# A change to a kernel

A Trainium2 kernel in Tile for eight cores. Each change is traced through the code before it is run; then its result is given, and at the end why.

## The inputs

From the reference program:

~~~python
kernel_name = 'mk_xattn_seq_d1_seqx_r8_5d478d'
_drawn_inputs = setup_float32
def setup_float32(seed: int=0):
    np.random.seed(seed)
    _w = jnp.asarray
    def _rec_inputs():
        import jax
        import jax.numpy as jnp
        _rk = jax.random.key(0)
        x = -0.0002928 + 1 * jax.random.normal(jax.random.fold_in(_rk, 1), (1, 1024, 128), jnp.float32)
        _lenS = 1024 - jax.random.randint(jax.random.fold_in(_rk, 7), (1,), 0, max(1, 1024 // 4) + 1, jnp.int32)
        _lenS2 = 6404 - jax.random.randint(jax.random.fold_in(_rk, 8), (1,), 0, max(1, 6404 // 4) + 1, jnp.int32)
        _ctx_1024P = jax.random.normal(jax.random.fold_in(_rk, 11), (1, 16, 128), jnp.float32)
        _ctx_1024c = jax.random.dirichlet(jax.random.fold_in(_rk, 511), 0.3 * jnp.ones((16,), jnp.float32), (1, 6404))
        _ctx_1024t = jnp.einsum('bsk,bkd->bsd', _ctx_1024c, _ctx_1024P)
        _ctx_1024t = _ctx_1024t * jax.lax.rsqrt(jnp.mean(jnp.square(_ctx_1024t)) + 1e-12) * 0.953939
        ctx_1024 = -1.39393e-06 + 0.999914 * (_ctx_1024t + 0.3 * jax.random.normal(jax.random.fold_in(_rk, 611), (1, 6404, 128), jnp.float32))
        return (x, ctx_1024)
    x, ctx_1024 = _rec_inputs()
    def _L0_xattn_setup():
        import jax, jax.numpy as jnp
        import numpy as np
        N_HEADS, D_MODEL, D_K, D_V = (16, 128, 64, 64)
        B, S = (2, 256)
        key = jax.random.key(0)
        k = jax.random.split(key, 7)
        s = 1.0 / np.sqrt(D_MODEL)
        return {'input_Q': jax.random.normal(k[0], (B, S, D_MODEL), jnp.float32), 'input_K': jax.random.normal(k[1], (B, S, D_MODEL), jnp.float32), 'input_V': jax.random.normal(k[2], (B, S, D_MODEL), jnp.float32), 'W_Q': jax.random.normal(k[3], (D_MODEL, N_HEADS * D_K), jnp.float32) * s, 'W_K': jax.random.normal(k[4], (D_MODEL, N_HEADS * D_K), jnp.float32) * s, 'W_V': jax.random.normal(k[5], (D_MODEL, N_HEADS * D_V), jnp.float32) * s, 'W_O': jax.random.normal(k[6], (N_HEADS * D_V, D_MODEL), jnp.float32) * s}
    _L0_xattn_all = _L0_xattn_setup()
    _L0_xattn_in = {k: v for k, v in _L0_xattn_all.items() if k in ('W_Q', 'W_K', 'W_V', 'W_O')}
    del _L0_xattn_all
    return {'x': x, 'ctx_1024': ctx_1024, 'L0_xattn_W_Q': _L0_xattn_in['W_Q'], 'L0_xattn_W_K': _L0_xattn_in['W_K'], 'L0_xattn_W_V': _L0_xattn_in['W_V'], 'L0_xattn_W_O': _L0_xattn_in['W_O']}
def setup_float32(seed=0):
    import zlib
    import numpy as np
    out = dict(_drawn_inputs(seed))
    spreads = {}
    factors = {}
    for name, (base, spread) in spreads.items():
        noise = np.random.default_rng([zlib.crc32(name.encode()), seed]).standard_normal(out[name].shape)
        drawn = base * np.exp(spread * noise) if base else spread * noise
        out[name] = jnp.asarray(drawn.astype(out[name].dtype))
    for name, factor in factors.items():
        out[name] = (out[name] * factor).astype(out[name].dtype)
    return out
def setup_inputs():
    return {k: jnp.asarray(v).astype(jnp.bfloat16) for k, v in setup_float32(0).items()}
~~~

## The kernel

This version passes the check below. Lines that stand in the diff are not repeated here, as marked.

~~~python
import contextlib
import concourse.bass as bass
import concourse.tile as tile
from concourse import mybir
from concourse.masks import make_identity
BF = mybir.dt.bfloat16
F32 = mybir.dt.float32
I32 = mybir.dt.int32
AF = mybir.ActivationFunctionType
ALU = mybir.AluOpType
ET = mybir.EngineType
NQ, D, NK = 1024, 128, 6404
NT = 50
NREM = NK - NT * 128
NJ = 8
CORES = [list(range(8))]
CHUNKS = [4] * 12 + [2]
STARTS = [sum(CHUNKS[:i]) for i in range(len(CHUNKS))]
QBS = [256, 256, 256, 128, 128]
NB = len(QBS)
FLAG_B = 2
SAFE_SCORE = 64.0
BOUND_LIMIT = (8.0 * SAFE_SCORE) ** 2
QOFF = [sum(QBS[:i]) for i in range(NB)]
def input_shard_spec():
    ax = ("core_a", "core_b", "hbm")
    return {
        "L0_xattn_W_Q": (None, ax),
        "L0_xattn_W_K": (None, ax),
        "L0_xattn_W_V": (None, ax),
        "L0_xattn_W_O": (ax, None),
    }
def where(t):
# ... lines 34 to 41 stand in the diff
    x_d = ins["x"][0]
    c_d = ins["ctx_1024"][0]
    out_d = outs[0][0]
    x_v = x_d.rearrange("(j p) d -> p j d", j=NJ)
    o_v = out_d.rearrange("(j p) d -> p j d", j=NJ)
    with contextlib.ExitStack() as es:
        cp = es.enter_context(tc.sbuf_pool(name="const", bufs=1))
# ... lines 49 to 55 stand in the diff
        wq = cp.tile([128, 128], BF, name="wq")
        wk = cp.tile([128, 128], BF, name="wk")
        wv = cp.tile([128, 128], BF, name="wv")
        wo = cp.tile([128, 128], BF, name="wo")
        x_sb = cp.tile([128, NJ, 128], BF, name="x_sb")
        xT0 = cp.tile([128, 256], BF, name="xT0")
        xT1 = cp.tile([128, 768], BF, name="xT1")
        qT0 = cp.tile([128, 256], BF, name="qT0")
        qT1 = cp.tile([128, 768], BF, name="qT1")
        ctail = cp.tile([128, 16], BF, name="ctail")
        cT_t = [cp.tile([128, n, 128], BF, name=f"cT{i}") for i, n in enumerate(CHUNKS)]
        kT_t = [cp.tile([128, n, 128], BF, name=f"kT{i}") for i, n in enumerate(CHUNKS)]
        v_t = [cp.tile([128, n, 2, 65], BF, name=f"v{i}") for i, n in enumerate(CHUNKS)]
        warm = cp.tile([128, 1], F32, name="warm")
        wsrc = cp.tile([128, 512], BF, name="wsrc")
        zk = cp.tile([128, 184], BF, name="zk")
        crep = cp.tile([128, 32, NREM], BF, name="crep")
        vrep = cp.tile([64, 2, 65], BF, name="vrep")
        vmask = cp.tile([64, 16], BF, name="vmask")
        vl = cp.tile([64, 8, 2, 65], BF, name="vl")
        pl = cp.tile([64, 128], BF, name="pl")
# ... lines 77 to 82 stand in the diff
        qsq = cp.tile([128, 1024], BF, name="qsq")
        mxs = cp.tile([128, 6], F32, name="mxs")
        bnd = cp.tile([128, 2], F32, name="bnd")
        bad = cp.tile([128, 1], I32, name="bad")
        def q_ap(b):
            return qT0[:] if b == 0 else qT1[:, QOFF[b] - 256:QOFF[b] - 256 + QBS[b]]
        nc.scalar.dma_start(out=wq[:], in_=ins["L0_xattn_W_Q"][:, :])
# ... lines 90 to 97 stand in the diff
            for _ in range(n):
                nc.tensor.matmul(hp[:, 0:cols], wsrc[:, 0:128], wsrc[:, 0:cols], start=True, stop=True)
        heat(6)
        def load_c(i):
            n, s = CHUNKS[i], STARTS[i]
            cf = cT_t[i][:].rearrange("p t k -> p (t k)")
            nc.sync.dma_start_transpose(out=cf, in_=c_d[s * 128:(s + n) * 128, :])
        nc.sync.dma_start_transpose(out=xT0[:], in_=x_d[0:256, :])
        for i in range(3):
            load_c(i)
        nc.sync.dma_start_transpose(out=xT1[:], in_=x_d[256:1024, :])
        for i in range(3, len(CHUNKS)):
            load_c(i)
        nc.sync.dma_start_transpose(out=ctail[:], in_=c_d[NK - 16:NK, :])
        nc.sync.dma_start(out=wo[:], in_=ins["L0_xattn_W_O"][:, :])
        nc.sync.dma_start(out=x_sb[:], in_=x_v)
        for i, n in enumerate(CHUNKS):
            nc.gpsimd.memset(v_t[i][:, :, :, 64:65], 1.0)
# ... lines 116 to 121 stand in the diff
        nc.gpsimd.memset(vrep[:, :, 64:65], 1.0)
        nc.gpsimd.memset(vmask[:], 1.0)
        nc.gpsimd.affine_select(out=vmask[:], in_=vmask[:], pattern=[[-4, 16]], base=0,
                                channel_multiplier=1, compare_op=ALU.is_ge, fill=0.0)
# ... lines 126 to 158 stand in the diff
            sq = ep.tile([128, 512], BF, tag="sq", name="sq")
            nc.vector.tensor_tensor(sq[:, 0:n * 128], kf, kf, ALU.mult)
            if n > 2:
                nc.vector.tensor_tensor(sq[:, 0:256], sq[:, 0:256], sq[:, 256:512], ALU.add)
            nc.vector.tensor_tensor(ksum[:, i * 128:(i + 1) * 128], sq[:, 0:128], sq[:, 128:256], ALU.add)
        def rest_norms():
            o = len(CHUNKS) * 128
            nc.gpsimd.tensor_tensor(ksum[:, o:o + 8], zk[:, 56:64], zk[:, 56:64], ALU.mult)
            nc.gpsimd.tensor_tensor(qsq[:, 0:256], qT0[:], qT0[:], ALU.mult)
            nc.gpsimd.tensor_tensor(qsq[:, 256:1024], qT1[:], qT1[:], ALU.mult)
        def norm_max(k):
            if k < 4:
                src = ksum[:, k * 418:(k + 1) * 418]
# ... lines 172 to 178 stand in the diff
            nc.vector.reduce_max(bnd[:, 0:1], mxs[:, 0:4], axis=mybir.AxisListType.X)
            nc.vector.reduce_max(bnd[:, 1:2], mxs[:, 4:6], axis=mybir.AxisListType.X)
            nc.vector.tensor_tensor(bnd[:, 0:1], bnd[:, 0:1], bnd[:, 1:2], ALU.mult)
# ... lines 182 to 234 stand in the diff
        def av_rem(b, acc):
            nq = QBS[b] // 128
            for h in range(2):
                for qt in range(nq):
                    j = QOFF[b] // 128 + qt
                    nc.tensor.matmul(acc[0][:, h * nq + qt, :], pl[:], vl[:, j, h, :],
                                     start=False, stop=True, skip_group_check=True)
# ... lines 242 to 251 stand in the diff
            nc.vector.tensor_tensor(cx[:].rearrange("p q h d -> p h q d"),
                                    tot[:, :, 0:64].rearrange("p (h q) d -> p h q d", h=2),
                                    rl[:].rearrange("p (h q) o -> p h q o", h=2).to_broadcast([128, 2, nq, 64]),
                                    ALU.mult)
            st8[b]["cx"] = cx
# ... lines 257 to 263 stand in the diff
            nc.vector.tensor_copy(cxT[:], tp[:])
# ... lines 265 to 277 stand in the diff
                    tc.collective(replica_groups=CORES, shared_outs=[r[:] for r in rbuf], sems=NB))
            cc = coll["cc"]
# ... lines 280 to 300 stand in the diff
                nc.vector.bn_stats(st[:, q, :], yp[:, q, :])
            for q in range(nq):
                nc.vector.bn_aggr(mv[:, q, :], st[:, q, :])
# ... lines 304 to 321 stand in the diff
                                        ALU.subtract, ALU.mult)
            nc.sync.dma_start(out=o_v[:, j0:j0 + nq, :], in_=o[:])
        def slow_path():
            ssend = cp.tile([128, NJ * 128], BF, name="ssend")
            srecv = cp.tile([128, 8, NJ * 128], BF, name="srecv")
            nch = len(CHUNKS)
            qall = cp.tile([128, NQ], BF, name="qall")
            nc.vector.tensor_copy(qall[:, 0:256], qT0[:])
            nc.vector.tensor_copy(qall[:, 256:1024], qT1[:])
            with tc.For_i(0, NJ, 1) as j:
                qs = ep.tile([128, 128], BF, tag="qs", name="qs")
                nc.vector.tensor_copy(qs[:], qall[:, bass.ds(j * 128, 128)])
                cx = ep.tile([128, 128], BF, tag="cx", name="scx")
                for h in range(2):
                    hr = slice(h * 64, h * 64 + 64)
                    q = qs[hr, :]
                    krem = zk[hr, 56 + 4 * h:60 + 4 * h]
                    def score(c):
                        sp = pp.tile([128, 512], F32, tag="s", name="ssp")
                        if c < nch:
                            w = CHUNKS[c] * 128
                            k = kT_t[c][hr, :, :].rearrange("p t k -> p (t k)")
                        else:
                            w, k = NREM, krem
                        nc.tensor.matmul(sp[:, 0:w], q, k, start=True, stop=True)
                        return sp, w
                    mx = ep.tile([128, nch + 1], F32, tag="smx", name="smx")
                    for c in range(nch + 1):
                        sp, w = score(c)
                        nc.vector.reduce_max(mx[:, c:c + 1], sp[:, 0:w], axis=mybir.AxisListType.X)
                    nb = ep.tile([128, 1], F32, tag="snb", name="snb")
                    nc.vector.reduce_max(nb[:], mx[:], axis=mybir.AxisListType.X)
                    nc.vector.tensor_scalar(nb[:], nb[:], -0.125, None, ALU.mult)
                    acc = pa.tile([128, 65], F32, tag="acc0", name="sacc")
                    for c in range(nch + 1):
# ... lines 357 to 363 stand in the diff
                            for t in range(n):
                                nc.tensor.transpose(tp[:, t, :], p[:, t * 128:(t + 1) * 128], ident[:])
                            nc.vector.tensor_copy(pT[:, 0:n, :], tp[:, 0:n, :])
                            for t in range(n):
                                nc.tensor.matmul(acc[:], pT[:, t, :], v_t[c][:, t, h, :],
                                                 start=(c == 0 and t == 0), stop=False)
                        else:
                            nc.tensor.transpose(tp[0:NREM, 0, :], p[:, 0:NREM], ident[:])
                            nc.vector.tensor_copy(pT[0:NREM, 0, :], tp[0:NREM, 0, :])
                            nc.tensor.matmul(acc[:], pT[0:NREM, 0, :], vrep[0:NREM, h, :], start=False, stop=True)
# ... lines 374 to 385 stand in the diff
                inc = cc.remote_dma_broadcast_einops(srecv[:], ssend[:], remote_sem=recv,
# ... lines 387 to 408 stand in the diff
            first, last = ts[0] == 0, ts[-1] == NT - 1
# ... lines 410 to 464 stand in the diff
            slow_path()
~~~

## The check

Each version is built for the chip and then run in the instruction-level simulator with its race detector on. The run must end, and the outputs must be finite and agree with the reference within bounds. A version can fail by a data race, a semaphore race, a deadlock, NaN or inf, wrong values, a read of memory that it has not written, or a refusal by the build. The simulator fills memory that was never written with NaN and refuses most reads of bytes that still belong to an earlier tile. Tile gives a tile its slot at its first write; tiles of one tag take their slots in the order in which the code first writes them, while other ready work may be reordered; a deadlock over slots is found when the kernel is built.

## Change 1, to the kernel above

~~~diff
--- before.py
+++ after.py
@@ -34,8 +34,24 @@
     for i in range(len(CHUNKS) - 1, -1, -1):
         if t >= STARTS[i]:
             return i, t - STARTS[i]
+def group_len(b):
+    return 2 if b == 0 else 768 // QBS[b]
+def places(b, n):
+    w = QBS[b]
+    if n * w < 768:
+        return [[(h, a * w) for h in range(2)] for a in range(n)]
+    d = 256 // w
+    used, out = [0, 0, 0], []
+    for a in range(n):
+        row = []
+        for h in range(2):
+            k = ((0, 0, 1), (1, 2, 2))[h][a // d]
+            row.append((k, used[k]))
+            used[k] += w
+        out.append(row)
+    return out
 def groups_of(b):
-    n = 512 // QBS[b]
+    n = group_len(b)
     return [list(range(g, min(g + n, NT))) for g in range(0, NT, n)]
 def kernel(tc: tile.TileContext, ins: dict, outs: list) -> None:
     nc = tc.nc
@@ -49,7 +65,6 @@
         wp = es.enter_context(tc.sbuf_pool(name="work", bufs=4))
         ep = es.enter_context(tc.sbuf_pool(name="ep", bufs=2))
         pp = es.enter_context(tc.psum_pool(name="ps", bufs=2))
-        pm = es.enter_context(tc.psum_pool(name="pm", bufs=1))
         pa = es.enter_context(tc.psum_pool(name="pacc", bufs=1))
         es.enter_context(tc.manual_schedule(engines={ET.PE, ET.Activation, ET.DVE, ET.SP}))
         ident = cp.tile([128, 128], BF, name="ident")
@@ -77,6 +92,9 @@
         wid = [QBS[b] + (2 if b == FLAG_B else 0) for b in range(NB)]
         rbuf = [cp.tile([128, 8, wid[b]], BF, name=f"rbuf{b}") for b in range(NB)]
         sbuf = [cp.tile([128, wid[b]], BF, name=f"sbuf{b}") for b in range(NB)]
+        woc = cp.tile([128, 128], BF, name="woc")
+        xc = cp.tile([128, 2, 128], BF, name="xc")
+        eps = cp.tile([128, 1], F32, name="eps")
         bo = cp.tile([128, 128], BF, name="bo")
         ones = cp.tile([128, 128], BF, name="ones")
         ksum = cp.tile([128, len(CHUNKS) * 128 + 8], BF, name="ksum")
@@ -90,8 +108,8 @@
         nc.scalar.dma_start(out=wk[:], in_=ins["L0_xattn_W_K"][:, :])
         nc.scalar.dma_start(out=wv[:], in_=ins["L0_xattn_W_V"][:, :])
         nc.vector.memset(wsrc[:], 0.0)
-        nc.vector.memset(warm[:], 0.0)
-        nc.scalar.activation(warm[:], warm[:], AF.Exp)
+        nc.vector.memset(warm[:], 1.0)
+        nc.scalar.activation(warm[:], warm[:], AF.Ln)
         hp0 = pa.tile([128, 512], F32, tag="acc1", name="hp0")
         def heat(n, cols=512, hp=None):
             hp = hp0 if hp is None else hp
@@ -116,6 +134,7 @@
         make_identity(nc, ident[:])
         nc.gpsimd.memset(zk[:], 0.0)
         nc.gpsimd.memset(ones[:], 1.0)
+        nc.gpsimd.memset(eps[:], 1e-5)
         nc.gpsimd.memset(bo[:], 0.0)
         nc.gpsimd.memset(bo[0:64, 0:64], 1.0)
         nc.gpsimd.memset(bo[64:128, 64:128], 1.0)
@@ -126,33 +145,38 @@
         nc.gpsimd.affine_select(out=vmask[:], in_=vmask[:], pattern=[[4, 16]], base=3,
                                 channel_multiplier=-1, compare_op=ALU.is_ge, fill=0.0)
         nc.gpsimd.tensor_copy(crep[:], ctail[:, 16 - NREM:16].unsqueeze(1).to_broadcast([128, 32, NREM]))
-        def q_first():
-            qp = pm.tile([128, 256], F32, tag="k", name="qp0")
-            nc.tensor.matmul(qp[:], wq[:], xT0[:], start=True, stop=True)
-            nc.vector.tensor_copy(qT0[:], qp[:])
-        def q_rest():
-            for tag, lo, hi in (("k", 0, 512), ("v", 512, 768)):
-                qp = pm.tile([128, hi - lo], F32, tag=tag, name="qp1")
-                nc.tensor.matmul(qp[:], wq[:], xT1[:, lo:hi], start=True, stop=True)
-                nc.vector.tensor_copy(qT1[:, lo:hi], qp[:])
-        def k_part(i, lo=0, hi=None, eng="dve"):
+        sps = {}
+        def spare(m):
+            return sps[m][:, 2, :]
+        def score_tile(m):
+            sps[m] = pp.tile([128, 3, 512], F32, tag="s", name="sp")
+        def misc(b, name):
+            return pa.tile([128, 512], F32, tag=f"acc{b % 2}", name=name)
+        def q_first(t):
+            nc.tensor.matmul(t[:, 0:256], wq[:], xT0[:], start=True, stop=True)
+            nc.vector.tensor_copy(qT0[:], t[:, 0:256])
+        def q_rest(ta, tb):
+            for t, lo, hi in ((ta, 0, 512), (tb, 512, 768)):
+                nc.tensor.matmul(t[:, 0:hi - lo], wq[:], xT1[:, lo:hi], start=True, stop=True)
+                nc.vector.tensor_copy(qT1[:, lo:hi], t[:, 0:hi - lo])
+        def k_part(sp, i, lo=0, hi=None, eng="dve"):
             hi = CHUNKS[i] if hi is None else hi
-            kp = pm.tile([128, hi - lo, 128], F32, tag="k", name="kp")
-            nc.tensor.matmul(kp[:].rearrange("p t k -> p (t k)"), wk[:],
-                             cT_t[i][:, lo:hi, :].rearrange("p t k -> p (t k)"), start=True, stop=True)
+            kp = sp[:, 0:(hi - lo) * 128]
+            nc.tensor.matmul(kp, wk[:], cT_t[i][:, lo:hi, :].rearrange("p t k -> p (t k)"), start=True, stop=True)
+            kd = kT_t[i][:, lo:hi, :].rearrange("p t k -> p (t k)")
             if eng == "act":
-                nc.scalar.copy(kT_t[i][:, lo:hi, :], kp[:])
+                nc.scalar.copy(kd, kp)
             else:
-                nc.vector.tensor_copy(kT_t[i][:, lo:hi, :], kp[:])
-        def v_part(i, lo=0, hi=None, eng="dve"):
+                nc.vector.tensor_copy(kd, kp)
+        def v_part(sp, i, lo=0, hi=None, eng="dve"):
             hi = CHUNKS[i] if hi is None else hi
-            vp = pm.tile([128, hi - lo, 2, 64], F32, tag="v", name="vp")
+            vp = sp[:, 0:(hi - lo) * 128].rearrange("p (t h d) -> p t h d", h=2, d=64)
             for t in range(lo, hi):
                 nc.tensor.matmul(vp[:, t - lo], cT_t[i][:, t, :], wv[:], start=True, stop=True)
             if eng == "act":
-                nc.scalar.copy(v_t[i][:, lo:hi, :, 0:64], vp[:])
+                nc.scalar.copy(v_t[i][:, lo:hi, :, 0:64], vp)
             else:
-                nc.vector.tensor_copy(v_t[i][:, lo:hi, :, 0:64], vp[:])
+                nc.vector.tensor_copy(v_t[i][:, lo:hi, :, 0:64], vp)
         def k_norms(i):
             n = CHUNKS[i]
             kf = kT_t[i][:].rearrange("p t k -> p (t k)")
@@ -172,7 +196,7 @@
             else:
                 src = qsq[:, (k - 4) * 512:(k - 3) * 512]
             w = src.shape[1]
-            t = pm.tile([128, 512], F32, tag="k", name="nrm")
+            t = misc(2, "nrm")
             nc.tensor.matmul(t[:, 0:w], bo[:], src, start=True, stop=True)
             nc.vector.reduce_max(mxs[:, k:k + 1], t[:, 0:w], axis=mybir.AxisListType.X)
         def bound_flag():
@@ -182,53 +206,61 @@
             nc.vector.tensor_scalar(sbuf[FLAG_B][:, 256:257], bnd[:, 0:1], BOUND_LIMIT, None, ALU.is_le)
             nc.vector.tensor_scalar(sbuf[FLAG_B][:, 257:258], bnd[:, 0:1], BOUND_LIMIT, None, ALU.is_le)
         def all_flags():
-            t = pm.tile([128, 8], F32, tag="k", name="flg")
-            nc.tensor.matmul(t[:], ones[:], rbuf[FLAG_B][:, :, 256], start=True, stop=True)
-            nc.vector.reduce_sum(bnd[:, 1:2], t[:], axis=mybir.AxisListType.X)
+            t = misc(4, "flg")
+            nc.tensor.matmul(t[:, 0:8], ones[:], rbuf[FLAG_B][:, :, 256], start=True, stop=True)
+            nc.vector.reduce_sum(bnd[:, 1:2], t[:, 0:8], axis=mybir.AxisListType.X)
             nc.vector.tensor_scalar(bad[:], bnd[:, 1:2], 1023.5, None, ALU.is_lt)
-        def rem_a():
-            tk = pm.tile([128, NREM], F32, tag="k", name="remk")
-            tv = pm.tile([128, 128], F32, tag="v", name="remv")
-            nc.tensor.matmul(tk[:], wk[:], ctail[:, 16 - NREM:16], start=True, stop=True)
-            nc.tensor.matmul(tv[:], crep[:].rearrange("p c k -> p (c k)"), wv[:], start=True, stop=True)
+        def rem_a(tk, tv):
+            tk, tv = tk[:, 0:NREM], tv[:, 0:128]
+            nc.tensor.matmul(tk, wk[:], ctail[:, 16 - NREM:16], start=True, stop=True)
+            nc.tensor.matmul(tv, crep[:].rearrange("p c k -> p (c k)"), wv[:], start=True, stop=True)
             nc.vector.tensor_copy(zk[0:64, 56:60], tk[0:64, :])
             nc.vector.tensor_copy(zk[64:128, 60:64], tk[64:128, :])
             nc.vector.tensor_copy(vrep[:, :, 0:64], tv[0:64, :].rearrange("p (h d) -> p h d", h=2))
             nc.gpsimd.tensor_tensor(vl[:], vrep[:].unsqueeze(1).to_broadcast([64, 8, 2, 65]),
                                     vmask[:].rearrange("p (j h) -> p j h", h=2).unsqueeze(3).to_broadcast([64, 8, 2, 65]),
                                     ALU.mult)
-        def rem_b():
-            t = pm.tile([128, 128], F32, tag="k", name="remb")
+        def rem_b(t):
+            t = t[:, 0:128]
             for j in range(NJ):
                 q = qT0[:, j * 128:(j + 1) * 128] if j < 2 else qT1[:, (j - 2) * 128:(j - 1) * 128]
-                nc.tensor.matmul(t[:], zk[:, 56 - 8 * j:184 - 8 * j], q, start=(j == 0), stop=(j == NJ - 1))
+                nc.tensor.matmul(t, zk[:, 56 - 8 * j:184 - 8 * j], q, start=(j == 0), stop=(j == NJ - 1))
             nc.scalar.activation(pl[:], t[0:64, :], AF.Exp, scale=0.125)
-        def qk(b, ts):
+        def qk(m, b, ts):
             n, w = len(ts), QBS[b]
-            sp = pp.tile([128, 2, 512], F32, tag="s", name="sp")
+            if m not in sps:
+                score_tile(m)
+            sp = sps[m]
             q = q_ap(b)
+            pl_ = places(b, n)
             for a, t in enumerate(ts):
                 i, o = where(t)
                 for h in range(2):
-                    nc.tensor.matmul(sp[:, h, a * w:(a + 1) * w],
+                    k, c = pl_[a][h]
+                    nc.tensor.matmul(sp[:, k, c:c + w],
                                      kT_t[i][h * 64:(h + 1) * 64, o, :],
                                      q[h * 64:(h + 1) * 64, :],
                                      start=True, stop=True)
-            p = wp.tile([128, 2, 512], BF, tag="p", name="p")
-            nc.scalar.activation(p[:, :, 0:n * w], sp[:, :, 0:n * w], AF.Exp, scale=0.125)
+            p = wp.tile([128, 3, 512], BF, tag="p", name="p")
+            if n * w < 768:
+                nc.scalar.activation(p[:, 0:2, 0:n * w], sp[:, 0:2, 0:n * w], AF.Exp, scale=0.125)
+            else:
+                nc.scalar.activation(p[:], sp[:], AF.Exp, scale=0.125)
             return p
         def av(b, acc, ts, p):
             w = QBS[b]
             nq = w // 128
+            pl_ = places(b, len(ts))
             for a, t in enumerate(ts):
                 i, o = where(t)
                 for h in range(2):
+                    k, c = pl_[a][h]
                     for qt in range(nq):
                         r = h * nq + qt
-                        for half in range(2):
-                            rows = slice(half * 64, half * 64 + 64)
+                        for half in range(len(acc)):
+                            rows = slice(half * 64, half * 64 + 64) if len(acc) == 2 else slice(0, 128)
                             nc.tensor.matmul(acc[half][:, r, :],
-                                             p[rows, h, a * w + qt * 128:a * w + (qt + 1) * 128],
+                                             p[rows, k, c + qt * 128:c + (qt + 1) * 128],
                                              v_t[i][rows, o, h, :],
                                              start=(t == 0 and r == 0), stop=(half == 1 and t == NT - 1),
                                              skip_group_check=True)
@@ -242,10 +274,13 @@
         st8 = [dict() for _ in range(NB)]
         def fin_a(b, acc):
             nq = QBS[b] // 128
-            a0 = ep.tile([128, 2 * nq, 65], F32, tag="a0", name="a0")
-            nc.vector.tensor_copy(a0[:], acc[0][:])
-            tot = ep.tile([128, 2 * nq, 65], F32, tag="tot", name="tot")
-            nc.vector.tensor_tensor(tot[:], a0[:], acc[1][:], ALU.add)
+            if len(acc) == 2:
+                a0 = ep.tile([128, 2 * nq, 65], F32, tag="a0", name="a0")
+                nc.vector.tensor_copy(a0[:], acc[0][:])
+                tot = ep.tile([128, 2 * nq, 65], F32, tag="tot", name="tot")
+                nc.vector.tensor_tensor(tot[:], a0[:], acc[1][:], ALU.add)
+            else:
+                tot = acc[0]
             rl = ep.tile([128, 2 * nq, 1], F32, tag="rl", name="rl")
             nc.vector.reciprocal(rl[:], tot[:, :, 64:65])
             cx = ep.tile([128, nq, 2, 64], BF, tag="cx", name="cx")
@@ -257,7 +292,7 @@
         def fin_b(b):
             nq = QBS[b] // 128
             cx = st8[b]["cx"]
-            tp = pm.tile([128, nq, 128], BF, tag="k", name="cxt")
+            tp = pa.tile([128, nq, 128], BF, tag=f"acc{(b + 1) % 2}" if b < NB - 1 else "acc0", name="cxt")
             for q in range(nq):
                 nc.tensor.transpose(tp[:, q, :], cx[:, q].rearrange("p h d -> p (h d)"), ident[:])
             cxT = ep.tile([128, nq, 128], BF, tag="cxT", name="cxT")
@@ -265,13 +300,13 @@
             st8[b]["cxT"] = cxT
         coll = {}
         ces = contextlib.ExitStack()
-        def fin_c(b):
+        def fin_c(b, tailt=None):
             nq = QBS[b] // 128
             cxT = st8[b]["cxT"]
-            op = pm.tile([128, nq, 128], F32, tag="v", name="op")
+            op = tailt[:, 1, :] if b == NB - 1 else misc(b + 1, "op")
             for q in range(nq):
-                nc.tensor.matmul(op[:, q, :], cxT[:, q, :], wo[:], start=True, stop=True)
-            nc.vector.tensor_copy(sbuf[b][:, 0:QBS[b]], op[:].rearrange("p q d -> p (q d)"))
+                nc.tensor.matmul(op[:, q * 128:(q + 1) * 128], cxT[:, q, :], woc[:], start=True, stop=True)
+            nc.vector.tensor_copy(sbuf[b][:, 0:QBS[b]], op[:, 0:QBS[b]])
             if b == 0:
                 nc.gpsimd.tensor_copy(rbuf[0][:, 0, 0:QBS[0]], sbuf[0][:, 0:QBS[0]])
                 coll["cc"] = ces.enter_context(
@@ -280,21 +315,33 @@
             inc = cc.remote_dma_broadcast_einops(rbuf[b][:], sbuf[b][:], remote_sem=cc.sems[b],
                                                  repeat="R p f -> S p R f")
             cc.wait_inc(cc.sems[b], inc, acquire=[rbuf[b][:]])
-        def layernorm(b, tail):
-            layernorm_of(rbuf[b][:, :, 0:QBS[b]], QOFF[b] // 128, QBS[b] // 128, tail)
-        def layernorm_of(rb, j0, nq, tail):
-            if tail:
-                yp = pm.tile([128, nq, 128], F32, tag="k", name="yp")
-                yf = yp[:].rearrange("p q d -> p (q d)")
-                nc.tensor.matmul(yf, ident[:], x_sb[:, j0:j0 + nq, :].rearrange("p j d -> p (j d)"),
-                                 start=True, stop=False)
-                for r in range(8):
-                    nc.tensor.matmul(yf, ident[:], rb[:, r, :], start=False, stop=(r == 7))
-            else:
-                yp = ep.tile([128, nq, 128], F32, tag="yps", name="yps")
-                yf = yp[:].rearrange("p q d -> p (q d)")
-                nc.vector.reduce_sum(yf, rb.rearrange("p r f -> p f r"), axis=mybir.AxisListType.X)
-                nc.vector.tensor_tensor(yp[:], yp[:], x_sb[:, j0:j0 + nq, :], ALU.add)
+        def center(dst, src, n):
+            ms = ep.tile([128, n], F32, tag="ms", name="ms")
+            nc.vector.reduce_sum(ms[:], src, axis=mybir.AxisListType.X)
+            nc.vector.tensor_scalar(ms[:], ms[:], 1.0 / 128, None, ALU.mult)
+            for j in range(n):
+                nc.vector.tensor_scalar(dst[:, j, :], src[:, j, :], ms[:, j:j + 1], None, ALU.subtract)
+        def ln_x(b, yp):
+            nc.tensor.matmul(yp, ident[:], xc[:, b - 3, :], start=True, stop=False)
+        def ln_tail(b, yp):
+            for r in range(8):
+                nc.tensor.matmul(yp, ident[:], rbuf[b][:, r, :], start=False, stop=(r == 7))
+            ss = ep.tile([128, 1], F32, tag="ss", name="ss")
+            jk = ep.tile([128, 128], BF, tag="jk", name="jk")
+            nc.scalar.activation(jk[:], yp, AF.Square, accum_out=ss[:])
+            y = ep.tile([128, 1], F32, tag="yt", name="yt")
+            nc.scalar.activation(y[:], ss[:], AF.Ln, scale=1.0 / 128, bias=eps[:])
+            nc.scalar.activation(y[:], y[:], AF.Exp, scale=-0.5)
+            o = ep.tile([128, 128], BF, tag="ot", name="ot")
+            nc.scalar.activation(o[:], yp, AF.Copy, scale=y[:])
+            nc.scalar.dma_start(out=o_v[:, QOFF[b] // 128, :], in_=o[:])
+        def layernorm(b):
+            layernorm_of(rbuf[b][:, :, 0:QBS[b]], QOFF[b] // 128, QBS[b] // 128)
+        def layernorm_of(rb, j0, nq):
+            yp = ep.tile([128, nq, 128], F32, tag="yps", name="yps")
+            yf = yp[:].rearrange("p q d -> p (q d)")
+            nc.vector.reduce_sum(yf, rb.rearrange("p r f -> p f r"), axis=mybir.AxisListType.X)
+            nc.vector.tensor_tensor(yp[:], yp[:], x_sb[:, j0:j0 + nq, :], ALU.add)
             st = ep.tile([128, nq, 6], F32, tag="st", name="st")
             mv = ep.tile([128, nq, 2], F32, tag="mv", name="mv")
             for q in range(nq):
@@ -304,18 +351,14 @@
             v = ep.tile([128, nq], F32, tag="v", name="v")
             nc.vector.tensor_scalar(v[:], mv[:, :, 1], 1e-5, None, ALU.add)
             y = ep.tile([128, nq], F32, tag="y", name="y")
-            if tail:
-                nc.scalar.activation(v[:], v[:], AF.Sqrt)
-                nc.vector.reciprocal(y[:], v[:])
-            else:
-                nc.vector.tensor_scalar(y[:].bitcast(I32), v[:].bitcast(I32), 1, None, ALU.arith_shift_right)
-                nc.vector.tensor_scalar(y[:].bitcast(I32), y[:].bitcast(I32), -1.0, float(0x5f3759df),
-                                        ALU.mult, ALU.add)
-                t = ep.tile([128, nq], F32, tag="t", name="t")
-                for _ in range(3):
-                    nc.vector.tensor_tensor(t[:], y[:], y[:], ALU.mult)
-                    nc.vector.scalar_tensor_tensor(t[:], t[:], -0.5, v[:], ALU.mult, ALU.mult)
-                    nc.vector.scalar_tensor_tensor(y[:], t[:], 1.5, y[:], ALU.add, ALU.mult)
+            nc.vector.tensor_scalar(y[:].bitcast(I32), v[:].bitcast(I32), 1, None, ALU.arith_shift_right)
+            nc.vector.tensor_scalar(y[:].bitcast(I32), y[:].bitcast(I32), -1.0, float(0x5f3759df),
+                                    ALU.mult, ALU.add)
+            t = ep.tile([128, nq], F32, tag="t", name="t")
+            for _ in range(3):
+                nc.vector.tensor_tensor(t[:], y[:], y[:], ALU.mult)
+                nc.vector.scalar_tensor_tensor(t[:], t[:], -0.5, v[:], ALU.mult, ALU.mult)
+                nc.vector.scalar_tensor_tensor(y[:], t[:], 1.5, y[:], ALU.add, ALU.mult)
             o = ep.tile([128, nq, 128], BF, tag="o", name="o")
             for q in range(nq):
                 nc.vector.tensor_scalar(o[:, q, :], yp[:, q, :], mv[:, q, 0:1], y[:, q:q + 1],
@@ -357,7 +400,7 @@
                         sp, w = score(c)
                         p = wp.tile([128, 512], BF, tag="p", name="sp_p")
                         nc.scalar.activation(p[:, 0:w], sp[:, 0:w], AF.Exp, bias=nb[:], scale=0.125)
-                        tp = pm.tile([128, 4, 128], BF, tag="k", name="stp")
+                        tp = pa.tile([128, 4, 128], BF, tag="acc1", name="stp")
                         pT = wp.tile([128, 4, 128], BF, tag="spT", name="spT")
                         if c < nch:
                             n = CHUNKS[c]
@@ -374,12 +417,12 @@
                     rl = ep.tile([128, 1], F32, tag="srl", name="srl")
                     nc.vector.reciprocal(rl[:], acc[:, 64:65])
                     nc.vector.tensor_scalar(cx[:, h * 64:(h + 1) * 64], acc[:, 0:64], rl[:], None, ALU.mult)
-                tp = pm.tile([128, 128], BF, tag="k", name="scxt")
+                tp = pa.tile([128, 128], BF, tag="acc1", name="scxt")
                 nc.tensor.transpose(tp[:], cx[:], ident[:])
                 cxT = ep.tile([128, 128], BF, tag="cxT", name="scxT")
                 nc.vector.tensor_copy(cxT[:], tp[:])
-                op = pm.tile([128, 128], F32, tag="v", name="sop")
-                nc.tensor.matmul(op[:], cxT[:], wo[:], start=True, stop=True)
+                op = pp.tile([128, 128], F32, tag="s", name="sop")
+                nc.tensor.matmul(op[:], cxT[:], woc[:], start=True, stop=True)
                 nc.vector.tensor_copy(ssend[:, bass.ds(j * 128, 128)], op[:])
             with tc.collective(replica_groups=CORES, shared_outs=[srecv[:]], sems=1) as cc:
                 (recv,) = cc.sems
@@ -387,22 +430,25 @@
                                                      repeat="R p f -> S p R f")
                 cc.wait_inc(recv, inc, acquire=[srecv[:]])
             for b in range(4):
-                layernorm_of(srecv[:, :, b * 256:(b + 1) * 256], 2 * b, 2, True)
+                layernorm_of(srecv[:, :, b * 256:(b + 1) * 256], 2 * b, 2)
         LA = 2
         seq = [(b, ts) for b in range(NB) for ts in groups_of(b)]
         ps, accs = {}, {}
-        q_first()
+        qp0 = pa.tile([128, 512], F32, tag="acc0", name="qp0")
+        score_tile(0)
+        score_tile(1)
+        q_first(qp0)
         heat(2, 256)
-        k_part(0, 0, 2)
+        k_part(spare(0), 0, 0, 2)
         heat(1, 256)
-        v_part(0, 0, 2, "act")
-        ps[0] = qk(*seq[0])
-        k_part(0, 2, 4)
-        v_part(0, 2, 4)
-        ps[1] = qk(*seq[1])
-        k_part(1)
+        v_part(spare(1), 0, 0, 2, "act")
+        ps[0] = qk(0, *seq[0])
+        k_part(spare(0), 0, 2, 4)
+        v_part(spare(1), 0, 2, 4)
+        ps[1] = qk(1, *seq[1])
+        k_part(spare(0), 1)
         heat(2, 256)
-        v_part(1)
+        v_part(spare(1), 1)
         nkv = 2
         gi = 0
         for n, (b, ts) in enumerate(seq):
@@ -410,55 +456,61 @@
             if first:
                 gi = 0
                 nq = QBS[b] // 128
-                accs[b] = [pa.tile([128, 2 * nq, 65], F32, tag=f"acc{h}", name=f"acc{h}") for h in range(2)]
+                tags = ("acc0", "acc1") if b == 0 else (f"acc{(b + 1) % 2}",)
+                accs[b] = [pa.tile([128, 2 * nq, 65], F32, tag=g, name=g) for g in tags]
             m = n + LA
             if m < len(seq):
-                ps[m] = qk(*seq[m])
+                ps[m] = qk(m, *seq[m])
             av(b, accs[b], ts, ps.pop(n))
             if b == 0:
                 if nkv < len(CHUNKS) and STARTS[nkv] <= 2 * (n + LA + 2):
-                    k_part(nkv)
-                    v_part(nkv)
+                    k_part(spare(n + 1), nkv)
+                    v_part(spare(n + 2), nkv)
                     nkv += 1
                 if gi == 19:
-                    rem_a()
+                    rem_a(spare(n + 1), spare(n + 2))
                 if gi == 21:
-                    q_rest()
+                    q_rest(spare(n + 1), spare(n + 2))
                     rest_norms()
-                if gi == 23:
-                    rem_b()
+                if gi == 22:
+                    rem_b(spare(n + 2))
                 if gi == 24:
                     av_rem(b, accs[b])
             else:
+                if gi == 1:
+                    if b == 1:
+                        center(woc[:].unsqueeze(1), wo[:].unsqueeze(1), 1)
+                    fin_b(b - 1)
+                    av_rem(b, accs[b])
                 if gi == 2:
-                    fin_b(b - 1)
-                if gi == 3:
-                    av_rem(b, accs[b])
-                if gi == 4:
                     fin_c(b - 1)
-                if b == 1 and 6 <= gi - (gi > 10) < 19:
-                    k_norms(gi - (gi > 10) - 6) if gi != 10 else None
-                if b == 2 and 5 <= gi < 11:
-                    norm_max(gi - 5)
-                if b == 2 and gi == 17:
+                if b == 1 and 3 <= gi < 16:
+                    k_norms(gi - 3)
+                if b == 1 and gi == 8:
+                    layernorm(0)
+                if b == 2 and 3 <= gi < 9:
+                    norm_max(gi - 3)
+                if b == 2 and gi == 9:
                     bound_flag()
-                if b == 4 and gi == 8:
+                    layernorm(1)
+                if b == 3 and gi == 3:
+                    center(xc[:], x_sb[:, 6:8, :], 2)
+                if b == 3 and gi == 5:
+                    layernorm(2)
+                if b == 4 and gi == 4:
                     all_flags()
-                if b <= 2 and gi == 11:
-                    layernorm(b - 1, False)
-                if b == 4 and gi == 6:
-                    layernorm(2, False)
             if last:
                 fin_a(b, accs[b])
             gi += 1
-        nc.scalar.activation(warm[:], warm[:], AF.Sqrt)
-        heat2 = pp.tile([128, 512], F32, tag="s", name="hp1")
-        heat(4, 512, heat2)
+        tailt = pp.tile([128, 3, 512], F32, tag="s", name="tailt")
+        yps = pp.tile([128, 3, 512], F32, tag="s", name="ypt")
         fin_b(NB - 1)
-        fin_c(NB - 1)
-        layernorm(NB - 2, True)
-        heat(4, 512, heat2)
-        layernorm(NB - 1, True)
+        fin_c(NB - 1, tailt)
+        ln_x(3, yps[:, 0, 0:128])
+        ln_x(4, yps[:, 1, 0:128])
+        ln_tail(3, yps[:, 0, 0:128])
+        heat(12, 128, tailt[:, 0, :])
+        ln_tail(4, yps[:, 1, 0:128])
         ces.close()
         flag = nc.values_load(bad[0:1, 0:1], min_val=0, max_val=1)
         with tc.If(flag != 0):
~~~

### Trace

1. Hunks in order.
- `group_len`, `places`, `groups_of`: groups become 2 key tiles for b=0 and 768/w otherwise, with a (bank, column) per key tile and head.
- Pools: `pm` goes, leaving `pp` (bufs=2) and `pa`.
- New SBUF: `woc`, `xc`, `eps`. `warm` is 1.0 with `Ln`; `eps` gets a gpsimd memset.
- `spare`, `score_tile`, `misc`; q/k/v projections and remainder work move to bank 2 of score tiles; `nrm` and `flg` use acc tags.
- `qk`, `av`: three-bank score and p tiles; one full-row accumulator for b>0.
- `fin_a/b/c`: `tot = acc[0]`, acc tags for `cxt`/`op`, `woc` for `wo`.
- `center`, `ln_x`, `ln_tail` replace the tail layernorm. Slow path: `stp`/`scxt` on acc1, `sop` on tag s.
- Main loop: new placement by gi; new tail.

2. PSUM space. `pp` "s" is [128,3,512] F32, 6144 B, three banks; two slots make 6. acc0 and acc1 are at most one bank each. The total is 8 of 8. Slow-path tags are only s, acc0 and acc1, so nothing is added there.

3. `places` by hand. b=0, n=2: 512 < 768, so head h sits in bank h at columns 0 and 256. b=1, n=3, d=1: a0 gives (0,0),(1,0); a1 gives (0,256),(2,0); a2 gives (1,256),(2,256). b=3, w=128, n=6, d=2: bank 0 holds a0–a3 of h0; bank 1 holds a0,a1 of h1 and a4,a5 of h0; bank 2 holds a2–a5 of h1. Every bank fills to 512 without overlap. The last groups (50 = 16·3+2 and 8·6+2) have n=2 and take the simple form; `av` calls `places` with the same `len(ts)`. The partial exponential writes just `0:n*w` of two banks, which is all `av` reads.

4. Can two row tiles collide in bank 1? h=0 uses array rows 0–63, h=1 rows 64–127. For w=256 the order is a0h0(bank 0), a0h1(1), a1h0(0), a1h1(2), a2h0(1), a2h1(2). Bank 1 takes a0h1 and then a2h0, from different row tiles, and the Trainium skill's PSUM page calls simultaneous writes of that kind a collision. However, a2h0 shares its rows with a1h0, which separates them by a full 256-column stream; the TensorE page says matmuls start and end in program order, so a0h1 ends no later than a1h0. For w=128, a1h1 and a4h0 are separated by four matmuls. Overlap in time is not reached, though this remains the closest access of the change.

5. Score slots. Tiles 0 and 1 are first written by `k_part(spare(0),0,0,2)` and `v_part(spare(1),...)`, in that order. All startup uses of tile 0 come before `qk(2)` at n=0. At trip n, `qk(n+2)` reuses slot n%2 after tile n's last reader; then `spare(n+1)` and `spare(n+2)` are the two live tiles. Tile n+1 is last touched at trip n, and tile n+3 first written at n+1. No access to a tile follows its successor in its slot, so no cycle forms.

6. Does bank 2 clash with scores? Chunk k+2 is projected at n=2k: STARTS[2]=8 ≤ 8 at n=0, STARTS[12]=48 ≤ 48 at n=20. `rem_a` is n=19 (tiles 20,21), `q_rest` n=21 (22,23), `rem_b` n=22 (24). Tile 24 is the last b=0 tile, and b=0 scores use banks 0 and 1 only. Three-bank groups begin with tile 25 at n=23. Chunk 12 is first needed by `qk(24)` at n=22, and qT1, written at n=21, by `qk(25)`: the producers come first.

7. acc tags. hp0 on acc1 and qp0 on acc0 precede accs[0]. b=1 accumulates in acc0 while `cxt`/`op` of b=0 use acc1; b=2 in acc1, with `cxt`, `op` and `nrm` (`misc(2)`) on acc0; b=3 in acc0, others on acc1; b=4 in acc1, with `cxt`, `op` and `flg` (`misc(4)`) on acc0. The last `cxt` is acc0. Each but hp0 is read by DVE before the tag's next first write, and `fin_a`'s direct PSUM reads precede the next `fin_b`. The order can always advance.

8. Accumulation bits. `start=(t == 0 and r == 0)` clears the bank once; other r regions have clear bits and overwrite. For one accumulator `rows` is 0:128, so all keys are included once. `av_rem` at gi=1 follows t=0. Its `stop=True` falls mid-group and later matmuls carry neither flag; the skill says last_mm behaves as 0x0, and `skip_group_check=True` stands. `av_rem`'s rows 0–63 overlap the full-array rows, so it cannot run beside them as a separate row tile.

9. `fin_a` operands: reciprocal has one PSUM input, the multiply has PSUM `tot` and SBUF `rl`. At most one PSUM tensor is met.

10. `center`: `ms` is [128,1] or [128,2] F32 from bf16 rows. `woc` is written at b=1 gi=1, before the first `fin_c(0)` at gi=2. Subtracting each W_O row's mean over columns removes the token mean of the attention output, which layernorm removes anyway; blocks 0–2 therefore keep their result. `xc` covers j=6,7, matching QOFF 768 and 896, and is written at b=3 gi=3 before `ln_x`.

11. Tail. `tailt` is first written in `fin_c(4)` (bank 1), `yps` next by `ln_x(3)`: first-write order agrees with the slots. `yps` banks 0 and 1 hold separate groups, so neither `start=True` clears the other. ACT reads bank 0 while PE adds into bank 1, and heat writes `tailt` bank 0, while the `op` copy read bank 1. Is variance right without a mean? The sum of `xc` and eight centred partials has mean near zero up to bf16 rounding; Square with `accum_out`, Ln at 1/128 plus `eps`, Exp at -0.5 give the inverse root. `rbuf[3]` and `rbuf[4]` have width 128. `eps` comes from a tracked memset. A pointer scale on Copy fits ACTIVATE's listed [128,1] scale.

12. Cross-core order. `layernorm(0)` at b=1 gi=8 follows the send at gi=2; `layernorm(1)` at b=2 gi=9, `layernorm(2)` at b=3 gi=5 and `all_flags` at b=4 gi=4 likewise follow their sends. `bound_flag` at b=2 gi=9 follows six `norm_max` calls and precedes `fin_c(2)`. `k_norms` runs for 13 chunks at gi 3..15 of 17. `fin_c(4)` precedes `ln_tail(3)`, so no core withholds a send.

13. Slow path: sacc holds acc0, `stp` and `scxt` rotate on acc1, `sop` on s; each is read before the next write. SBUF growth is about 4 KiB for p plus small tiles, so no sum is taken.

14. No fault was followed to an end. The riskiest access is bank 1 shared by both heads' row tiles, closed by `k = ((0, 0, 1), (1, 2, 2))[h][a // d]`, which places whole matmuls between them. The forecast is a pass, with a residual risk of a collision rule stricter than time overlap.

Verdict before the run: it passes the check (chance of passing: 77 in 100).

### Result

The version failed with a data race.

~~~text
concourse.bass_interp.WorkerRaceCondition: Worker process crashed during simulation: 1 (exit code 1), 2 (exit code 1), 3 (exit code 1), 4 (exit code 1), 5 (exit code 1), 6 (exit code 1), 7 (exit code 1), 8 (exit code 1)
Worker 1 raised bass_rust.PsumBankConflict: PSUM bank conflict (core 0): PE WRITE(sp_915) and the earlier PE WRITE(sp_915) both use PSUM bank 4, partitions 0-31, and nothing orders them: the earlier instruction is PE instruction #1116 and engine PE is only synchronized with PE instructions through #1064. PSUM collision: two Tensor Engine matmuls from different row tiles (stationary operands at SBUF partitions 64 and 0, tiling mode 64x128) write the same PSUM bank quadrant (partitions 0-127 and 0-127) without ordering. The PE array runs different row tiles of one tiling mode concurrently; on tr [cut]
Prior Instruction I-917 :  PE Matmult out=[dt.float32@sp_915_set+512:[[1536, 128], [1, 256]]] in=[dt.bfloat16@qT1_120_set+49152:[[768, 64], [1, 256]], dt.bfloat16@kT0_135_set+32768:[[512, 64], [1, 128]]] start_tensor_calc=True stop_tensor_calc=True tile_size=(64, 128) tile_position=(64, 0) ldweights=False  layer=timed_kernel
Current Instruction I-920 :  PE Matmult out=[dt.float32@sp_915_set+768:[[1536, 128], [1, 256]]] in=[dt.bfloat16@qT1_120_set:[[768, 64], [1, 256]], dt.bfloat16@kT0_135_set+256:[[512, 64], [1, 128]]] start_tensor_calc=True stop_tensor_calc=True tile_size=(64, 128) tile_position=(0, 0) ldweights=False  layer=timed_kernel
Prior Instruction Traceback:
File "kernel.py", line 463, in kernel
ps[m] = qk(m, *seq[m])
File "kernel.py", line 240, in qk
nc.tensor.matmul(sp[:, k, c:c + w],
~~~

## Trying a fix

Step 4 named this pair and wrongly cleared it: I-917 (row tile 64) and I-920 (row tile 0) are a0h1 and a2h0, both in bank 1 of `sp`, the message's bank 4. Queue order does not order different row tiles. Each bank must hold one head.

~~~diff
--- before.py
+++ after.py
@@ -36,22 +36,12 @@
             return i, t - STARTS[i]
 def group_len(b):
-    return 2 if b == 0 else 768 // QBS[b]
-def places(b, n):
-    w = QBS[b]
-    if n * w < 768:
-        return [[(h, a * w) for h in range(2)] for a in range(n)]
-    d = 256 // w
-    used, out = [0, 0, 0], []
-    for a in range(n):
-        row = []
-        for h in range(2):
-            k = ((0, 0, 1), (1, 2, 2))[h][a // d]
-            row.append((k, used[k]))
-            used[k] += w
-        out.append(row)
-    return out
+    return 2 if b == 0 else 3
+def places(b, ts):
+    return [(*ts[k][a], k, a * QBS[b]) for a in range(len(ts[0])) for k in range(len(ts))]
 def groups_of(b):
     n = group_len(b)
-    return [list(range(g, min(g + n, NT))) for g in range(0, NT, n)]
+    d = 512 // QBS[b]
+    banks = [[(t, h) for t in range(s, min(s + d, NT))] for s in range(0, NT, d) for h in range(2)]
+    return [banks[g:g + n] for g in range(0, len(banks), n)]
 def kernel(tc: tile.TileContext, ins: dict, outs: list) -> None:
     nc = tc.nc
@@ -228,20 +218,17 @@
             nc.scalar.activation(pl[:], t[0:64, :], AF.Exp, scale=0.125)
         def qk(m, b, ts):
-            n, w = len(ts), QBS[b]
+            n, w = len(ts[0]), QBS[b]
             if m not in sps:
                 score_tile(m)
             sp = sps[m]
             q = q_ap(b)
-            pl_ = places(b, n)
-            for a, t in enumerate(ts):
+            for t, h, k, c in places(b, ts):
                 i, o = where(t)
-                for h in range(2):
-                    k, c = pl_[a][h]
-                    nc.tensor.matmul(sp[:, k, c:c + w],
-                                     kT_t[i][h * 64:(h + 1) * 64, o, :],
-                                     q[h * 64:(h + 1) * 64, :],
-                                     start=True, stop=True)
+                nc.tensor.matmul(sp[:, k, c:c + w],
+                                 kT_t[i][h * 64:(h + 1) * 64, o, :],
+                                 q[h * 64:(h + 1) * 64, :],
+                                 start=True, stop=True)
             p = wp.tile([128, 3, 512], BF, tag="p", name="p")
-            if n * w < 768:
+            if len(ts) < 3:
                 nc.scalar.activation(p[:, 0:2, 0:n * w], sp[:, 0:2, 0:n * w], AF.Exp, scale=0.125)
             else:
@@ -251,18 +238,15 @@
             w = QBS[b]
             nq = w // 128
-            pl_ = places(b, len(ts))
-            for a, t in enumerate(ts):
+            for t, h, k, c in places(b, ts):
                 i, o = where(t)
-                for h in range(2):
-                    k, c = pl_[a][h]
-                    for qt in range(nq):
-                        r = h * nq + qt
-                        for half in range(len(acc)):
-                            rows = slice(half * 64, half * 64 + 64) if len(acc) == 2 else slice(0, 128)
-                            nc.tensor.matmul(acc[half][:, r, :],
-                                             p[rows, k, c + qt * 128:c + (qt + 1) * 128],
-                                             v_t[i][rows, o, h, :],
-                                             start=(t == 0 and r == 0), stop=(half == 1 and t == NT - 1),
-                                             skip_group_check=True)
+                for qt in range(nq):
+                    r = h * nq + qt
+                    for half in range(len(acc)):
+                        rows = slice(half * 64, half * 64 + 64) if len(acc) == 2 else slice(0, 128)
+                        nc.tensor.matmul(acc[half][:, r, :],
+                                         p[rows, k, c + qt * 128:c + (qt + 1) * 128],
+                                         v_t[i][rows, o, h, :],
+                                         start=(t == 0 and r == 0), stop=(half == 1 and t == NT - 1),
+                                         skip_group_check=True)
         def av_rem(b, acc):
             nq = QBS[b] // 128
@@ -453,5 +437,5 @@
         gi = 0
         for n, (b, ts) in enumerate(seq):
-            first, last = ts[0] == 0, ts[-1] == NT - 1
+            first, last = ts[0][0] == (0, 0), ts[-1][-1] == (NT - 1, 1)
             if first:
                 gi = 0
~~~

Each score bank now belongs to one head, so one row tile, while three-bank groups stay. Group counts stay 25, 17, 17, 9, 9; each last group holds two equally filled banks. The pair t=0, h=0 is still first, so `start` clears each accumulator once. No space is added. The risk is a second fault after block 1, such as `av_rem` beside full-row matmuls or the new tail, none of which the first run is shown to have cleared. Chance of passing: 80 in 100.

The patched version passed the check.

The pass bears out the cause: the patched version is clean in the simulator, though it was not run on a chip. It cures the fault, since a score tile's bank now takes one head only. Three-bank groups and the single exponential per group stay. In the three-bank groups a key tile's two heads no longer always fall in one group: a full group holds two banks of one head and one of the other. The same patch covers the 128-wide blocks.

## Why change 1 failed

The deciding rule is in the message and in the Trainium skill's PSUM page: different row tiles of one tiling mode may not write the same quadrant of a bank at the same time, and software must synchronise them. Both matmuls here write partitions 0-127. The old kernel's `sp[:, h, a * w:(a + 1) * w]` gave each head its own bank. On a chip such writes in flight together raise an error, or give wrong sums when narrow; whether two matmuls between them prevent the overlap was not run.

The trace in hindsight. Step 4 found the pair and closed it with "Overlap in time is not reached". It took in-order starts and ends, plus the stream of a1h0 between the two writes, for synchronisation. Tile gives two TensorE instructions queue order only, which does not suffice across row tiles.

The hunk for `qk` showed it: `kT_t[i][h * 64:(h + 1) * 64, o, :]` sets the row tile by h, while the change's `places` gives bank 1 to both h, with no wait on another engine between. The same flaw holds at w=128, where a1h1 and a4h0 share bank 1 with four matmuls between them; the failing run stopped before that pair.

Step 14 is also false: it cites the `k = ...` line as closing the risk, although that line creates the sharing. The patched version drops it and fills each bank from one head.

Two slips change nothing. Step 1 moves all q/k/v projections to bank 2, although `q_first(qp0)` writes an acc0 tile. Step 6 names `qk(25)` as the user of qT1, although `rest_norms` at n=21 and `rem_b` at n=22 read it earlier; both still follow `q_rest`.

To carry over. When a change repacks the outputs of matmuls that use fewer than all the array's rows into PSUM banks, list for each bank and quadrant the start partitions of the stationary operands. If two row tiles of one tiling mode share a bank quadrant, require a real wait or an explicit drain between them and do not accept queue order or intervening matmuls of that mode.
